# Completion counts for the start-up parameter loads and the per-block embedding gathers in a raw-semaphore CIN and MLP tower kernel

A Trainium2 kernel in raw Bass, reviewed for correctness before it was run.

## The reference

~~~python
import numpy as np
import jax
import jax.numpy as jnp
def _softmax(x, axis=-1):
    return jax.nn.softmax(x, axis=axis)
def _gelu(x):
    return jax.nn.gelu(x, approximate=True)
def _silu(x):
    return jax.nn.silu(x)
def _sigmoid(x):
    return jax.nn.sigmoid(x)
def _layernorm(x, axis=-1, eps=1e-05):
    m = jnp.mean(x, axis=axis, keepdims=True)
    v = jnp.var(x, axis=axis, keepdims=True)
    return (x - m) / jnp.sqrt(v + eps)
def _scatter_add(tgt, idx, src, axis=0):
    return tgt.at[idx].add(src)
def _segment_sum(src, seg, n):
    return jax.ops.segment_sum(src, seg, n)
kernel_name = 'mk_dlrm_tower_d1_rec_r8_0808de'
def setup_inputs(seed: int=0):
    np.random.seed(seed)
    _w = jnp.asarray
    def _rec_inputs():
        import jax
        import jax.numpy as jnp
        _tk = jax.random.key(seed)
        dense_ctx = jax.random.normal(jax.random.fold_in(_tk, 190), (1024, 16), jnp.float32)
        ids = jnp.stack([jax.random.randint(jax.random.fold_in(_tk, 200 + f), (1024,), 0, v, jnp.int32) for f, v in enumerate([1000, 1250, 1250, 125000, 12500, 1000, 125000, 1250, 125000, 1000, 12500, 12500, 125000, 1000, 125000, 1250, 12500, 1000, 1250, 1000, 1250, 1000, 125000, 125000, 1250, 12500, 1250, 1000, 1250, 1000, 1000, 125000, 1000, 125000, 1250, 125000, 12500, 125000, 1000])], axis=1)
        tbl_0 = 0.05 * jax.random.normal(jax.random.fold_in(_tk, 500 + 0), (1000, 16), jnp.float32)
        tbl_1 = 0.05 * jax.random.normal(jax.random.fold_in(_tk, 500 + 1), (1250, 16), jnp.float32)
        tbl_2 = 0.05 * jax.random.normal(jax.random.fold_in(_tk, 500 + 2), (1250, 16), jnp.float32)
        tbl_3 = 0.05 * jax.random.normal(jax.random.fold_in(_tk, 500 + 3), (125000, 16), jnp.float32)
        tbl_4 = 0.05 * jax.random.normal(jax.random.fold_in(_tk, 500 + 4), (12500, 16), jnp.float32)
        tbl_5 = 0.05 * jax.random.normal(jax.random.fold_in(_tk, 500 + 5), (1000, 16), jnp.float32)
        tbl_6 = 0.05 * jax.random.normal(jax.random.fold_in(_tk, 500 + 6), (125000, 16), jnp.float32)
        tbl_7 = 0.05 * jax.random.normal(jax.random.fold_in(_tk, 500 + 7), (1250, 16), jnp.float32)
        tbl_8 = 0.05 * jax.random.normal(jax.random.fold_in(_tk, 500 + 8), (125000, 16), jnp.float32)
        tbl_9 = 0.05 * jax.random.normal(jax.random.fold_in(_tk, 500 + 9), (1000, 16), jnp.float32)
        tbl_10 = 0.05 * jax.random.normal(jax.random.fold_in(_tk, 500 + 10), (12500, 16), jnp.float32)
        tbl_11 = 0.05 * jax.random.normal(jax.random.fold_in(_tk, 500 + 11), (12500, 16), jnp.float32)
        tbl_12 = 0.05 * jax.random.normal(jax.random.fold_in(_tk, 500 + 12), (125000, 16), jnp.float32)
        tbl_13 = 0.05 * jax.random.normal(jax.random.fold_in(_tk, 500 + 13), (1000, 16), jnp.float32)
        tbl_14 = 0.05 * jax.random.normal(jax.random.fold_in(_tk, 500 + 14), (125000, 16), jnp.float32)
        tbl_15 = 0.05 * jax.random.normal(jax.random.fold_in(_tk, 500 + 15), (1250, 16), jnp.float32)
        tbl_16 = 0.05 * jax.random.normal(jax.random.fold_in(_tk, 500 + 16), (12500, 16), jnp.float32)
        tbl_17 = 0.05 * jax.random.normal(jax.random.fold_in(_tk, 500 + 17), (1000, 16), jnp.float32)
        tbl_18 = 0.05 * jax.random.normal(jax.random.fold_in(_tk, 500 + 18), (1250, 16), jnp.float32)
        tbl_19 = 0.05 * jax.random.normal(jax.random.fold_in(_tk, 500 + 19), (1000, 16), jnp.float32)
        tbl_20 = 0.05 * jax.random.normal(jax.random.fold_in(_tk, 500 + 20), (1250, 16), jnp.float32)
        tbl_21 = 0.05 * jax.random.normal(jax.random.fold_in(_tk, 500 + 21), (1000, 16), jnp.float32)
        tbl_22 = 0.05 * jax.random.normal(jax.random.fold_in(_tk, 500 + 22), (125000, 16), jnp.float32)
        tbl_23 = 0.05 * jax.random.normal(jax.random.fold_in(_tk, 500 + 23), (125000, 16), jnp.float32)
        tbl_24 = 0.05 * jax.random.normal(jax.random.fold_in(_tk, 500 + 24), (1250, 16), jnp.float32)
        tbl_25 = 0.05 * jax.random.normal(jax.random.fold_in(_tk, 500 + 25), (12500, 16), jnp.float32)
        tbl_26 = 0.05 * jax.random.normal(jax.random.fold_in(_tk, 500 + 26), (1250, 16), jnp.float32)
        tbl_27 = 0.05 * jax.random.normal(jax.random.fold_in(_tk, 500 + 27), (1000, 16), jnp.float32)
        tbl_28 = 0.05 * jax.random.normal(jax.random.fold_in(_tk, 500 + 28), (1250, 16), jnp.float32)
        tbl_29 = 0.05 * jax.random.normal(jax.random.fold_in(_tk, 500 + 29), (1000, 16), jnp.float32)
        tbl_30 = 0.05 * jax.random.normal(jax.random.fold_in(_tk, 500 + 30), (1000, 16), jnp.float32)
        tbl_31 = 0.05 * jax.random.normal(jax.random.fold_in(_tk, 500 + 31), (125000, 16), jnp.float32)
        tbl_32 = 0.05 * jax.random.normal(jax.random.fold_in(_tk, 500 + 32), (1000, 16), jnp.float32)
        tbl_33 = 0.05 * jax.random.normal(jax.random.fold_in(_tk, 500 + 33), (125000, 16), jnp.float32)
        tbl_34 = 0.05 * jax.random.normal(jax.random.fold_in(_tk, 500 + 34), (1250, 16), jnp.float32)
        tbl_35 = 0.05 * jax.random.normal(jax.random.fold_in(_tk, 500 + 35), (125000, 16), jnp.float32)
        tbl_36 = 0.05 * jax.random.normal(jax.random.fold_in(_tk, 500 + 36), (12500, 16), jnp.float32)
        tbl_37 = 0.05 * jax.random.normal(jax.random.fold_in(_tk, 500 + 37), (125000, 16), jnp.float32)
        tbl_38 = 0.05 * jax.random.normal(jax.random.fold_in(_tk, 500 + 38), (1000, 16), jnp.float32)
        _rk = jax.random.fold_in(_tk, 7)
        W_top1 = 0.0606339 * jax.random.normal(jax.random.fold_in(_tk, 801), (272, 512), jnp.float32)
        W_top2 = 0.0441942 * jax.random.normal(jax.random.fold_in(_tk, 802), (512, 256), jnp.float32)
        W_top3 = 0.0625 * jax.random.normal(jax.random.fold_in(_tk, 803), (256, 1), jnp.float32)
        b_top1 = jnp.zeros((512,), jnp.float32)
        b_top2 = jnp.zeros((256,), jnp.float32)
        return (dense_ctx, ids, tbl_0, tbl_1, tbl_2, tbl_3, tbl_4, tbl_5, tbl_6, tbl_7, tbl_8, tbl_9, tbl_10, tbl_11, tbl_12, tbl_13, tbl_14, tbl_15, tbl_16, tbl_17, tbl_18, tbl_19, tbl_20, tbl_21, tbl_22, tbl_23, tbl_24, tbl_25, tbl_26, tbl_27, tbl_28, tbl_29, tbl_30, tbl_31, tbl_32, tbl_33, tbl_34, tbl_35, tbl_36, tbl_37, tbl_38, W_top1, b_top1, W_top2, b_top2, W_top3)
    dense_ctx, ids, tbl_0, tbl_1, tbl_2, tbl_3, tbl_4, tbl_5, tbl_6, tbl_7, tbl_8, tbl_9, tbl_10, tbl_11, tbl_12, tbl_13, tbl_14, tbl_15, tbl_16, tbl_17, tbl_18, tbl_19, tbl_20, tbl_21, tbl_22, tbl_23, tbl_24, tbl_25, tbl_26, tbl_27, tbl_28, tbl_29, tbl_30, tbl_31, tbl_32, tbl_33, tbl_34, tbl_35, tbl_36, tbl_37, tbl_38, W_top1, b_top1, W_top2, b_top2, W_top3 = _rec_inputs()
    def _L0_rec_setup():
        import jax, jax.numpy as jnp
        import numpy as np
        B, F0, D = (256, 39, 16)
        LAYER_SIZES = [128, 128, 128]
        key = jax.random.key(seed)
        ks = jax.random.split(key, 1 + 2 * len(LAYER_SIZES))
        inputs = jax.random.normal(ks[0], (B, F0, D), dtype=jnp.float32)
        out = {'inputs': inputs}
        field_nums = [F0]
        for i, size in enumerate(LAYER_SIZES):
            fk = field_nums[-1]
            fan_in = F0 * fk
            scale = np.sqrt(2.0 / (fan_in + size)).astype(np.float32)
            out[f'w{i}'] = jax.random.normal(ks[1 + 2 * i], (F0, fk, size), dtype=jnp.float32) * scale
            out[f'b{i}'] = jnp.zeros((size,), dtype=jnp.float32)
            field_nums.append(size // 2)
        return out
    _L0_rec_all = _L0_rec_setup()
    _L0_rec_in = {k: v for k, v in _L0_rec_all.items() if k in ('w0', 'w1', 'w2', 'b0', 'b1', 'b2')}
    del _L0_rec_all
    return {'dense_ctx': dense_ctx, 'ids': ids, 'tbl_0': tbl_0, 'tbl_1': tbl_1, 'tbl_2': tbl_2, 'tbl_3': tbl_3, 'tbl_4': tbl_4, 'tbl_5': tbl_5, 'tbl_6': tbl_6, 'tbl_7': tbl_7, 'tbl_8': tbl_8, 'tbl_9': tbl_9, 'tbl_10': tbl_10, 'tbl_11': tbl_11, 'tbl_12': tbl_12, 'tbl_13': tbl_13, 'tbl_14': tbl_14, 'tbl_15': tbl_15, 'tbl_16': tbl_16, 'tbl_17': tbl_17, 'tbl_18': tbl_18, 'tbl_19': tbl_19, 'tbl_20': tbl_20, 'tbl_21': tbl_21, 'tbl_22': tbl_22, 'tbl_23': tbl_23, 'tbl_24': tbl_24, 'tbl_25': tbl_25, 'tbl_26': tbl_26, 'tbl_27': tbl_27, 'tbl_28': tbl_28, 'tbl_29': tbl_29, 'tbl_30': tbl_30, 'tbl_31': tbl_31, 'tbl_32': tbl_32, 'tbl_33': tbl_33, 'tbl_34': tbl_34, 'tbl_35': tbl_35, 'tbl_36': tbl_36, 'tbl_37': tbl_37, 'tbl_38': tbl_38, 'W_top1': W_top1, 'b_top1': b_top1, 'W_top2': W_top2, 'b_top2': b_top2, 'W_top3': W_top3, 'L0_rec_w0': _L0_rec_in['w0'], 'L0_rec_w1': _L0_rec_in['w1'], 'L0_rec_w2': _L0_rec_in['w2'], 'L0_rec_b0': _L0_rec_in['b0'], 'L0_rec_b1': _L0_rec_in['b1'], 'L0_rec_b2': _L0_rec_in['b2']}
def reference(dense_ctx, ids, tbl_0, tbl_1, tbl_2, tbl_3, tbl_4, tbl_5, tbl_6, tbl_7, tbl_8, tbl_9, tbl_10, tbl_11, tbl_12, tbl_13, tbl_14, tbl_15, tbl_16, tbl_17, tbl_18, tbl_19, tbl_20, tbl_21, tbl_22, tbl_23, tbl_24, tbl_25, tbl_26, tbl_27, tbl_28, tbl_29, tbl_30, tbl_31, tbl_32, tbl_33, tbl_34, tbl_35, tbl_36, tbl_37, tbl_38, W_top1, b_top1, W_top2, b_top2, W_top3, L0_rec_w0, L0_rec_w1, L0_rec_w2, L0_rec_b0, L0_rec_b1, L0_rec_b2):
    import jax
    import jax.numpy as jnp
    def _L0_rec_ref(inputs, w0, w1, w2, b0, b1, b2):
        import jax, jax.numpy as jnp
        import numpy as np
        B, F0, D = (256, 39, 16)
        LAYER_SIZES = [128, 128, 128]
        x0 = inputs
        xk = inputs
        params = [(w0, b0), (w1, b1), (w2, b2)]
        n_layers = len(params)
        direct = []
        for idx, (W, b) in enumerate(params):
            z = jnp.einsum('bhd,bkd,hks->bsd', x0, xk, W) + b[None, :, None]
            z = jax.nn.relu(z)
            if idx != n_layers - 1:
                half = z.shape[1] // 2
                xk = z[:, :half, :]
                direct.append(z[:, half:, :])
            else:
                direct.append(z)
        logit = jnp.sum(jnp.concatenate(direct, axis=1), axis=-1)
        return logit
    e = jnp.stack([tbl_0[ids[:, 0]], tbl_1[ids[:, 1]], tbl_2[ids[:, 2]], tbl_3[ids[:, 3]], tbl_4[ids[:, 4]], tbl_5[ids[:, 5]], tbl_6[ids[:, 6]], tbl_7[ids[:, 7]], tbl_8[ids[:, 8]], tbl_9[ids[:, 9]], tbl_10[ids[:, 10]], tbl_11[ids[:, 11]], tbl_12[ids[:, 12]], tbl_13[ids[:, 13]], tbl_14[ids[:, 14]], tbl_15[ids[:, 15]], tbl_16[ids[:, 16]], tbl_17[ids[:, 17]], tbl_18[ids[:, 18]], tbl_19[ids[:, 19]], tbl_20[ids[:, 20]], tbl_21[ids[:, 21]], tbl_22[ids[:, 22]], tbl_23[ids[:, 23]], tbl_24[ids[:, 24]], tbl_25[ids[:, 25]], tbl_26[ids[:, 26]], tbl_27[ids[:, 27]], tbl_28[ids[:, 28]], tbl_29[ids[:, 29]], tbl_30[ids[:, 30]], tbl_31[ids[:, 31]], tbl_32[ids[:, 32]], tbl_33[ids[:, 33]], tbl_34[ids[:, 34]], tbl_35[ids[:, 35]], tbl_36[ids[:, 36]], tbl_37[ids[:, 37]], tbl_38[ids[:, 38]]], axis=1)
    z = _L0_rec_ref(e, L0_rec_w0, L0_rec_w1, L0_rec_w2, L0_rec_b0, L0_rec_b1, L0_rec_b2)
    z = z.reshape(z.shape[0], -1)
    h = jnp.concatenate([z, dense_ctx], axis=1)
    h = jnp.maximum(h @ W_top1 + b_top1, 0.0)
    h = jnp.maximum(h @ W_top2 + b_top2, 0.0)
    y = h @ W_top3
    return y
_drawn_inputs = setup_inputs
def setup_inputs(seed=0):
    import zlib
    import numpy as np
    out = dict(_drawn_inputs(seed))
    spreads = {'b_top1': (0.0, 2.0),
     'b_top2': (0.0, 2.0),
     'L0_rec_b0': (0.0, 0.339),
     'L0_rec_b1': (0.0, 0.532),
     'L0_rec_b2': (0.0, 0.8)}
    factors = {'tbl_0': 8.0,
     'tbl_1': 8.0,
     'tbl_2': 8.0,
     'tbl_3': 8.0,
     'tbl_4': 8.0,
     'tbl_5': 8.0,
     'tbl_6': 8.0,
     'tbl_7': 8.0,
     'tbl_8': 8.0,
     'tbl_9': 8.0,
     'tbl_10': 8.0,
     'tbl_11': 8.0,
     'tbl_12': 8.0,
     'tbl_13': 8.0,
     'tbl_14': 8.0,
     'tbl_15': 8.0,
     'tbl_16': 8.0,
     'tbl_17': 8.0,
     'tbl_18': 8.0,
     'tbl_19': 8.0,
     'tbl_20': 8.0,
     'tbl_21': 8.0,
     'tbl_22': 8.0,
     'tbl_23': 8.0,
     'tbl_24': 8.0,
     'tbl_25': 8.0,
     'tbl_26': 8.0,
     'tbl_27': 8.0,
     'tbl_28': 8.0,
     'tbl_29': 8.0,
     'tbl_30': 8.0,
     'tbl_31': 8.0,
     'tbl_32': 8.0,
     'tbl_33': 8.0,
     'tbl_34': 8.0,
     'tbl_35': 8.0,
     'tbl_36': 8.0,
     'tbl_37': 8.0,
     'tbl_38': 8.0,
     'L0_rec_w0': 8.0,
     'L0_rec_w1': 6.195,
     'L0_rec_w2': 4.8,
     'dense_ctx': 8.0}
    for name, (base, spread) in spreads.items():
        noise = np.random.default_rng([zlib.crc32(name.encode()), seed]).standard_normal(out[name].shape)
        drawn = base * np.exp(spread * noise) if base else spread * noise
        out[name] = jnp.asarray(drawn.astype(out[name].dtype))
    for name, factor in factors.items():
        out[name] = (out[name] * factor).astype(out[name].dtype)
    return out
~~~

## The kernel before

This version failed with a semaphore race:

~~~text
SemaphoreRace: Activation (I-933) waits for semaphore $105 weights_loaded >= 208, which can be met by SP (I-66) (incremented it to 16), SP (I-67) (incremented it to 32), SP (I-68) (incremented it to 48), SP (I-69) (incremented it to 64), SP (I-70) (incremented it to 80), SP (I-71) (incremented it to 96), SP (I-72) (incremented it to 112), SP (I-73) (incremented it to 128), SP (I-74) (incremented it to 144), SP (I-75) (incremented it to 160), SP (I-76) (incremented it to 176), SP (I-77) (incremented it to 192), SP (I-78) (incremented it to 208) and also by SP (I-67) (incremented it to 32), SP (I-68) (incremented it to 48), SP (I-69) (incremented it to 64), SP (I-70) (incremented it to 80), SP (I-71) (incremented it to 96), SP (I-72) (incremented it to 112), SP (I-73) (incremented it to 128), SP (I-74) (incremented it to 144), SP (I-75) (incremented it to 160), SP (I-76) (incremented it to 176), SP (I-77) (incremented it to 192), SP (I-78) (incremented it to 208), SP (I-79) (incremented it to 224): on hardware the wait may pass after either.
~~~

~~~python
from contextlib import ExitStack
import concourse.bass as bass
from concourse import mybir
F32 = mybir.dt.float32
I32 = mybir.dt.int32
ALU = mybir.AluOpType
ACT = mybir.ActivationFunctionType
AX_X = mybir.AxisListType.X
P = 128
FIELDS = 39
DIM = 16
SHIFTS = FIELDS // 2 + 1
SPC = P // FIELDS
ROWS0 = SPC * FIELDS
CHUNKS0 = -(-SHIFTS // SPC)
XROWS = FIELDS + CHUNKS0 * SPC - 1
UNITS = 128
HALF = UNITS // 2
CHUNKS = (FIELDS + 1) // 2
N = 512
DPT = N // P
TPB = DIM // DPT
PAIRS = CHUNKS // 2
PAIRS0 = -(-CHUNKS0 // 2)
PER_STEP = 2 * PAIRS + PAIRS0
SLOTS = 6
LOADS = 5
CPL = CHUNKS // LOADS
AHEAD = 2
class Tile:
    def __init__(self, first, turn=None):
        self.first, self.turn = first, turn
    def plus(self, n):
        return Tile(self.first + n, self.turn)
    def count(self, each, offset=0):
        fixed = each * self.first + offset
        return fixed if self.turn is None else self.turn * (each * TPB) + fixed
    def blocks(self, each=1, offset=0):
        fixed = each * (self.first // TPB) + offset
        return fixed if self.turn is None else self.turn * each + fixed
    def visits(self, ring, each=1, offset=0):
        fixed = each * (self.first // ring) + offset
        return fixed if self.turn is None else self.turn * (each * TPB // ring) + fixed
def wait(eng, semaphore, value):
    if not isinstance(value, int) or value > 0:
        eng.wait_ge(semaphore, value)
def build_kernel(nc, dense_ctx, ids, tables, W_top1, b_top1, W_top2, b_top2, W_top3,
                 w0, w1, w2, b0, b1, b2, y):
    B = ids.shape[0]
    BLOCKS = B // P
    TILES = BLOCKS * TPB
    CTX = dense_ctx.shape[1]
    T1 = W_top1.shape[1]
    T2 = W_top2.shape[1]
    M1, M2 = T1 // P, T2 // P
    LOOP0 = AHEAD
    TURNS = (TILES - 2 * AHEAD) // TPB
    WEIGHT_LOADS = 13
    x_rows = nc.dram_tensor("x_rows", (TILES, XROWS, N), F32, kind="Internal").ap()
    w0_k = nc.dram_tensor("w0_k", (FIELDS, XROWS, UNITS), F32, kind="Internal").ap()
    w0_h = nc.dram_tensor("w0_h", (XROWS, FIELDS, UNITS), F32, kind="Internal").ap()
    with ExitStack() as ctx:
        def sb(name, shape, dt=F32):
            return ctx.enter_context(nc.sbuf_tensor(name, shape, dt))
        def bank(name):
            return ctx.enter_context(nc.psum_tensor(name, [P, N], F32))
        def sem(name):
            return ctx.enter_context(nc.semaphore(name))
        ident = sb("ident", [P, P])
        w0s = sb("w0s", [P, CHUNKS0, UNITS])
        w1s = sb("w1s", [P, CHUNKS, UNITS])
        w2s = sb("w2s", [P, CHUNKS, UNITS])
        bias = sb("bias", [P, 3])
        bias_t1 = sb("bias_t1", [P, M1])
        bias_t2 = sb("bias_t2", [P, M2])
        wt1 = sb("wt1", [P, 2, T1])
        wt1c = sb("wt1c", [CTX, T1])
        wt2 = sb("wt2", [P, M1, T2])
        wt3 = sb("wt3", [P, M2])
        ctx_rows = sb("ctx_rows", [P, BLOCKS, CTX])
        idx_all = sb("idx_all", [P, BLOCKS, FIELDS], I32)
        idx = sb("idx", [P, FIELDS], I32)
        gathered = sb("gathered", [P, FIELDS, DIM])
        emb = sb("emb", [P, SPC, FIELDS * DIM])
        xt = sb("xt", [FIELDS, 2, N])
        x_shift = sb("x_shift", [ROWS0, CHUNKS0, N])
        x_rep = sb("x_rep", [P, 2, CHUNKS, N])
        prod = sb("prod", [P, SLOTS, 2, N])
        w0a, w0b = (prod[:, slot].rearrange("p a n -> p (a n)")[:, 0:CHUNKS0 * UNITS]
                    .rearrange("p (c s) -> p c s", s=UNITS) for slot in range(2))
        flat = x_rep[:].rearrange("p a c n -> p (a c n)")
        h1 = flat[:, 0:M1 * B].rearrange("p (m n) -> p m n", m=M1)
        h2 = flat[:, M1 * B:(M1 + M2) * B].rearrange("p (m n) -> p m n", m=M2)
        ctx_t = flat[0:CTX, (M1 + M2) * B:(M1 + M2 + 1) * B]
        y_row = flat[0:1, (M1 + M2 + 1) * B:(M1 + M2 + 2) * B]
        direct01 = sb("direct01", [P, TPB, N])
        direct2 = sb("direct2", [P, TPB, N])
        sum01 = sb("sum01", [P, B])
        sum2 = sb("sum2", [P, B])
        z = [bank("z_even"), bank("z_odd")]
        x0_bank = [bank("x0_even"), bank("x0_odd")]
        x1_bank = bank("x1_bank")
        x2_bank = bank("x2_bank")
        mlp = [bank("mlp_even"), bank("mlp_odd")]
        s_w0_ext = sem("w0_extended")
        s_w0_load = sem("w0_loaded")
        s_w0_zero = sem("w0_zeroed")
        s_w0 = sem("w0_ready")
        s_w12_zero = sem("w12_zeroed")
        s_w = sem("weights_loaded")
        s_ident0 = sem("ident_zeroed")
        s_ident = sem("ident_ready")
        s_ids = sem("ids_loaded")
        s_idx = sem("idx_ready")
        s_gather = sem("gather_landed")
        s_emb = sem("emb_ready")
        s_x0 = sem("x0_transposed")
        s_xt = sem("xt_ready")
        s_stored = sem("x_rows_stored")
        s_shift = sem("x_shift_loaded")
        s_rep = [[sem(f"x_rep_loaded_{p}_{g}") for g in range(LOADS)] for p in range(2)]
        s_prod = sem("prod_ready")
        s_used = sem("prod_used")
        s_x1 = sem("x1_ready")
        s_x2 = sem("x2_ready")
        s_d01 = sem("direct01_ready")
        s_d2 = sem("direct2_ready")
        s_sum01 = sem("sum01_ready")
        s_sum2 = sem("sum2_ready")
        s_ctx_t = sem("ctx_transposed")
        s_ctx = sem("ctx_ready")
        s_mm = sem("mlp_bank_full")
        s_act = sem("mlp_bank_read")
        s_out = sem("y_stored")
        def products(t, layer):
            if t.turn is None and t.first < 0:
                return 0
            last = t.turn is None and t.first == TILES - 1
            skipped = PAIRS0 if last and layer == 2 else 0
            return t.count(PER_STEP, PAIRS0 + {1: 0, 0: PAIRS, 2: PAIRS + PAIRS0}[layer] - skipped)
        def first_slot(t, layer):
            return products(Tile(t.first), layer) % SLOTS
        def stage(t, layer):
            if t.turn is None and t.first < 0:
                return 0
            last = t.turn is None and t.first == TILES - 1
            return t.count(3, {1: 1, 0: 2, 2: 3}[layer] - (1 if last and layer == 2 else 0))
        def z_of(t, layer):
            return z[stage(Tile(t.first), layer) % 2]
        def steps(eng, body):
            for t in range(-AHEAD, LOOP0):
                body(Tile(t))
            with eng.Fori(0, TURNS) as turn:
                for k in range(TPB):
                    body(Tile(LOOP0 + k, turn))
            for t in range(LOOP0 + TURNS * TPB, TILES):
                body(Tile(t))
        def has_layers12(t):
            return t.turn is not None or t.first >= 0
        def has_layer0(t):
            return t.turn is not None or -1 <= t.first < TILES - 1
        def has_transposes(t):
            return t.turn is not None or t.first < TILES - AHEAD
        block = ctx.enter_context(nc.Block())
        @block.sync
        def _(sp):
            sp.dma_start(idx_all[:], ids.rearrange("(b p) f -> p b f", p=P)).then_inc(s_ids, 16)
            sp.dma_start(w0_k[:, 0:FIELDS, :], w0).then_inc(s_w0_ext, 16)
            sp.dma_start(w0_k[:, FIELDS:, :], w0[:, 0:XROWS - FIELDS, :]).then_inc(s_w0_ext, 16)
            sp.dma_start(w0_h[0:FIELDS, :, :], w0).then_inc(s_w0_ext, 16)
            sp.dma_start(w0_h[FIELDS:, :, :], w0[0:XROWS - FIELDS, :, :]).then_inc(s_w0_ext, 16)
            sp.wait_ge(s_w0_ext, 64)
            sp.wait_ge(s_w0_zero, 2)
            kf = w0_k.rearrange("h k s -> (h k) s")
            hf = w0_h.rearrange("h k s -> (h k) s")
            for r in range(SPC):
                n = CHUNKS0 - (SPC * (CHUNKS0 - 1) + r >= SHIFTS)
                rows = slice(FIELDS * r, FIELDS * (r + 1))
                sp.dma_start(w0a[rows, 0:n, :], bass.AP(
                    tensor=kf.tensor, offset=r * UNITS,
                    ap=[[(XROWS + 1) * UNITS, FIELDS], [SPC * UNITS, n], [1, UNITS]])).then_inc(s_w0_load, 16)
                c0 = 1 if r == 0 else 0
                sp.dma_start(w0b[rows, c0:n, :], bass.AP(
                    tensor=hf.tensor, offset=(SPC * c0 + r) * FIELDS * UNITS,
                    ap=[[(FIELDS + 1) * UNITS, FIELDS], [SPC * FIELDS * UNITS, n - c0],
                        [1, UNITS]])).then_inc(s_w0_load, 16)
            whole = (CHUNKS - 1) * P
            sp.wait_ge(s_w12_zero, 2)
            for w, ws in ((w1, w1s), (w2, w2s)):
                rows = w.rearrange("h k s -> (h k) s")
                sp.dma_start(ws[:, 0:CHUNKS - 1, :],
                             rows[0:whole].rearrange("(c p) s -> p c s", p=P)).then_inc(s_w, 16)
                sp.dma_start(ws[0:HALF, CHUNKS - 1, :], rows[whole:]).then_inc(s_w, 16)
            for n, b in enumerate((b0, b1, b2)):
                sp.dma_start(bias[:, n:n + 1], b.rearrange("(s a) -> s a", a=1)).then_inc(s_w, 16)
            sp.dma_start(bias_t1[:], b_top1.rearrange("(m p) -> p m", p=P), allow_slow_non_contiguous=True).then_inc(s_w, 16)
            sp.dma_start(bias_t2[:], b_top2.rearrange("(m p) -> p m", p=P), allow_slow_non_contiguous=True).then_inc(s_w, 16)
            sp.dma_start(wt1[:], W_top1[0:2 * P].rearrange("(c p) m -> p c m", p=P)).then_inc(s_w, 16)
            sp.dma_start(wt1c[:], W_top1[2 * P:]).then_inc(s_w, 16)
            sp.dma_start(wt2[:], W_top2.rearrange("(c p) m -> p c m", p=P)).then_inc(s_w, 16)
            sp.dma_start(wt3[:], W_top3.rearrange("(c p) a -> p (c a)", p=P), allow_slow_non_contiguous=True).then_inc(s_w, 16)
            sp.dma_start(ctx_rows[:], dense_ctx.rearrange("(b p) c -> p b c", p=P)).then_inc(s_w, 16)
            def source(row, first, pattern):
                return bass.AP(tensor=row.tensor, offset=row.offset + first * N, ap=pattern)
            def body(t):
                if has_layer0(t):
                    nxt = t.plus(1)
                    par = nxt.first % 2
                    row = x_rows[nxt.count(1)] if nxt.turn is None else x_rows[bass.ds(nxt.count(1), 1)]
                    for g in range(LOADS):
                        if t.turn is not None or t.first >= 1:
                            wait(sp, s_prod, products(t.plus(-1), 2) + (g + 1) * (CPL // 2))
                        for half in range(2):
                            src = source(row, 2 * CPL * g + half, [[0, HALF], [2 * N, CPL], [1, N]])
                            sp.dma_start(x_rep[HALF * half:HALF * (half + 1), par, CPL * g:CPL * (g + 1), :],
                                         src).then_inc(s_rep[par][g], 16)
                if has_transposes(t):
                    nxt = t.plus(AHEAD)
                    row = x_rows[nxt.count(1)] if nxt.turn is None else x_rows[bass.ds(nxt.count(1), 1)]
                    wait(sp, s_xt, nxt.count(1, 1))
                    now = xt[:, nxt.first % 2, :]
                    sp.dma_start(source(row, 0, [[N, FIELDS], [1, N]]), now).then_inc(s_stored, 16)
                    if has_layer0(t):
                        wait(sp, s_prod, products(t, 0) + PAIRS0)
                    sp.dma_start(source(row, FIELDS, [[N, XROWS - FIELDS], [1, N]]),
                                 now[0:XROWS - FIELDS, :]).then_inc(s_stored, 16)
                    wait(sp, s_stored, nxt.count(32, 32))
                    for r in range(SPC):
                        src = source(row, r, [[N, FIELDS], [SPC * N, CHUNKS0], [1, N]])
                        sp.dma_start(x_shift[FIELDS * r:FIELDS * (r + 1), :, :], src).then_inc(s_shift, 16)
            steps(sp, body)
            sp.wait_ge(s_w0_load, 16 * 2 * SPC)
            sp.wait_ge(s_out, 16)
        @block.gpsimd
        def _(pool):
            def gather(b):
                if not isinstance(b, int) or b >= 1:
                    pool.wait_ge(s_emb, b * 1)
                src = idx_all[:, b, :] if isinstance(b, int) else idx_all[:, bass.ds(b, 1), :]
                nc.gpsimd.tensor_copy(idx[:], src).then_inc(s_idx, 1)
                pool.wait_ge(s_idx, b + 1)
                pool.reg_add(landed, landed, 16 * FIELDS)
                for f in range(FIELDS):
                    nc.gpsimd.indirect_dma_start(
                        gathered[:, f, :], None, tables[f],
                        bass.IndirectOffsetOnAxis(ap=idx[:, f:f + 1], axis=0)).then_inc(s_gather, 16)
                pool.wait_ge(s_gather, pool.snap(landed, min_val=16 * FIELDS, max_val=16 * FIELDS * BLOCKS))
            landed = pool.alloc_register("landed")
            pool.reg_mov(landed, 0)
            pool.wait_ge(s_ids, 16)
            gather(0)
            pool.wait_ge(s_ident0, 1)
            nc.gpsimd.affine_select(out=ident[:], in_=ident[:], compare_op=ALU.not_equal, fill=1.0, base=0,
                                    pattern=[[-1, P]], channel_multiplier=1).then_inc(s_ident, 1)
            gather(1)
            with pool.Fori(2, BLOCKS) as b:
                gather(b)
        @block.scalar
        def _(act):
            act.wait_ge(s_w, 16 * WEIGHT_LOADS)
            def relu(out, z_rows, b):
                return nc.scalar.activation(out, z_rows, ACT.Relu, bias=b)
            def body(t):
                if has_transposes(t):
                    nxt = t.plus(AHEAD)
                    if nxt.first % TPB == 0:
                        wait(act, s_gather, nxt.blocks(16 * FIELDS, 16 * FIELDS))
                        wait(act, s_x0, nxt.count(1))
                        nc.scalar.copy(emb[:], gathered[:].rearrange("p f d -> p (f d)").unsqueeze(1)
                                       .to_broadcast([P, SPC, FIELDS * DIM])).then_inc(s_emb, 1)
                    wait(act, s_x0, nxt.count(1, 1))
                    wait(act, s_stored, nxt.count(32, -32))
                    nc.scalar.copy(xt[:, nxt.first % 2, :],
                                   x0_bank[nxt.first % 2][0:FIELDS, :]).then_inc(s_xt, 1)
                if has_layers12(t):
                    zz = z_of(t, 1)
                    wait(act, s_used, products(t, 1) + PAIRS)
                    relu(x2_bank[0:HALF, :], zz[0:HALF, :], bias[0:HALF, 1:2]).then_inc(s_x2, 1)
                    relu(x2_bank[HALF:P, :], zz[0:HALF, :], bias[0:HALF, 1:2]).then_inc(s_x2, 1)
                    if t.first % TPB == 0:
                        wait(act, s_sum01, t.blocks())
                    relu(direct01[HALF:P, t.first % TPB, :], zz[HALF:P, :],
                         bias[HALF:P, 1:2]).then_inc(s_d01, 1)
                if has_layer0(t):
                    nxt = t.plus(1)
                    zz = z_of(t, 0)
                    wait(act, s_used, products(t, 0) + PAIRS0)
                    relu(x1_bank[0:HALF, :], zz[0:HALF, :], bias[0:HALF, 0:1]).then_inc(s_x1, 1)
                    relu(x1_bank[HALF:P, :], zz[0:HALF, :], bias[0:HALF, 0:1]).then_inc(s_x1, 1)
                    if nxt.first % TPB == 0:
                        wait(act, s_sum01, nxt.blocks())
                    relu(direct01[0:HALF, nxt.first % TPB, :], zz[HALF:P, :],
                         bias[HALF:P, 0:1]).then_inc(s_d01, 1)
                if has_layers12(t):
                    zz = z_of(t, 2)
                    wait(act, s_used, products(t, 2) + PAIRS)
                    if t.first % TPB == 0:
                        wait(act, s_sum2, t.blocks())
                    relu(direct2[:, t.first % TPB, :], zz[:], bias[:, 2:3]).then_inc(s_d2, 1)
            steps(act, body)
            act.wait_ge(s_ctx_t, 1)
            for half in range(B // N):
                nc.scalar.copy(ctx_t[:, half * N:(half + 1) * N], mlp[half][0:CTX, :]).then_inc(s_ctx, 1)
            n = 0
            for half in range(B // N):
                for m in range(M1):
                    act.wait_ge(s_mm, n + 1)
                    relu(h1[:, m, half * N:(half + 1) * N], mlp[n % 2][:], bias_t1[:, m:m + 1]).then_inc(s_act, 1)
                    n += 1
                for m in range(M2):
                    act.wait_ge(s_mm, n + 1)
                    relu(h2[:, m, half * N:(half + 1) * N], mlp[n % 2][:], bias_t2[:, m:m + 1]).then_inc(s_act, 1)
                    n += 1
                act.wait_ge(s_mm, n + 1)
                nc.scalar.copy(y_row[:, half * N:(half + 1) * N], mlp[n % 2][0:1, :]).then_inc(s_act, 1)
                n += 1
            act.wait_ge(s_act, n)
            act.dma_start(y.rearrange("b a -> a b"), y_row).then_inc(s_out, 16)
            act.wait_ge(s_out, 16)
        @block.vector
        def _(dve):
            for w in (w0a, w0b):
                nc.vector.memset(w, 0.0).then_inc(s_w0_zero, 1)
            for w in (w1s, w2s):
                nc.vector.memset(w[HALF:P, CHUNKS - 1, :], 0.0).then_inc(s_w12_zero, 1)
            nc.vector.memset(ident[:], 0.0).then_inc(s_ident0, 1)
            dve.wait_ge(s_w0_load, 16 * 2 * SPC)
            nc.vector.tensor_tensor(w0s[0:ROWS0], w0a[0:ROWS0], w0b[0:ROWS0], ALU.add).then_inc(s_w0, 1)
            dve.wait_ge(s_w0, 1)
            def product(t, layer, j, xk, x0, rows):
                slot = (first_slot(t, layer) + j) % SLOTS
                wait(dve, s_used, products(t, layer) + (j + 1 - SLOTS))
                width = x0.shape[1]
                nc.vector.tensor_tensor(prod[0:rows, slot, 0:width, :],
                                        xk[0:rows, :].unsqueeze(1).to_broadcast([rows, width, N]),
                                        x0, ALU.mult).then_inc(s_prod, 1)
            def layer12(t, layer, xk, pairs):
                par = t.first % 2
                for j in pairs:
                    if layer == 1 and (2 * j) % CPL == 0:
                        g = 2 * j // CPL
                        dve.wait_ge(s_rep[par][g], t.visits(2, 32, 32))
                    product(t, layer, j, xk, x_rep[:, par, 2 * j:2 * j + 2, :], P)
            def add_dims(out, direct, t, done):
                b = t.blocks()
                cols = out[:, b * P:(b + 1) * P] if t.turn is None else out[:, bass.ds(b * P, P)]
                nc.vector.tensor_reduce(cols, direct[:].rearrange("p t (d b) -> p b (t d)", d=DPT),
                                        AX_X, ALU.add).then_inc(done, 1)
            def body(t):
                if has_layers12(t):
                    dve.wait_ge(s_x1, t.count(2, 2))
                    layer12(t, 1, x1_bank, range(PAIRS))
                if has_layer0(t):
                    nxt = t.plus(1)
                    dve.wait_ge(s_xt, nxt.count(1, 1))
                    dve.wait_ge(s_shift, nxt.count(16 * SPC, 16 * SPC))
                    for j in range(PAIRS0):
                        c = slice(2 * j, min(2 * j + 2, CHUNKS0))
                        product(t, 0, j, x0_bank[nxt.first % 2], x_shift[:, c, :], ROWS0)
                if has_layers12(t):
                    dve.wait_ge(s_x2, t.count(2, 2))
                    layer12(t, 2, x2_bank, range(3))
                    if t.first % TPB == TPB - 1:
                        dve.wait_ge(s_d01, t.count(2, 2))
                        add_dims(sum01, direct01, t, s_sum01)
                    layer12(t, 2, x2_bank, range(3, PAIRS))
                    if t.first % TPB == TPB - 1:
                        dve.wait_ge(s_d2, t.count(1, 1))
                        add_dims(sum2, direct2, t, s_sum2)
            steps(dve, body)
        @block.tensor
        def _(pe):
            pe.wait_ge(s_ident, 1)
            pe.wait_ge(s_w0, 1)
            pe.wait_ge(s_w, 16 * WEIGHT_LOADS)
            def layer(t, which, weights, rows, j, chunks, last):
                zz = z_of(t, which)
                pe.wait_ge(s_prod, products(t, which) + (j + 1))
                slot = (first_slot(t, which) + j) % SLOTS
                for i, c in enumerate(chunks):
                    mm = nc.tensor.matmul(zz[:], weights[0:rows, c, :], prod[0:rows, slot, i, :],
                                          start=(c == 0), stop=(c == last))
                mm.then_inc(s_used, 1)
            def body(t):
                if has_layers12(t):
                    wait(pe, s_d01, t.count(2, 1))
                    for j in range(PAIRS // 2):
                        layer(t, 1, w1s, P, j, (2 * j, 2 * j + 1), CHUNKS - 1)
                if has_transposes(t):
                    nxt = t.plus(AHEAD)
                    if nxt.first % TPB == 0:
                        wait(pe, s_emb, nxt.blocks(1, 1))
                    wait(pe, s_prod, products(t.plus(-1), 0) + PAIRS0 if has_layers12(t) else 0)
                    out = x0_bank[nxt.first % 2]
                    for i in range(DPT):
                        d = nxt.first % TPB * DPT + i
                        rows = emb[:].rearrange("p r (f d) -> p (r f) d", d=DIM)[:, :, d]
                        mm = nc.tensor.transpose(out[0:ROWS0, i * P:(i + 1) * P], rows, ident[:])
                    mm.then_inc(s_x0, 1)
                if has_layers12(t):
                    for j in range(PAIRS // 2, PAIRS):
                        layer(t, 1, w1s, P, j, (2 * j, 2 * j + 1), CHUNKS - 1)
                if has_layer0(t):
                    if has_layers12(t):
                        wait(pe, s_d2, t.count(1))
                    for j in range(PAIRS0):
                        layer(t, 0, w0s, ROWS0, j, range(2 * j, min(2 * j + 2, CHUNKS0)), CHUNKS0 - 1)
                if has_layers12(t):
                    if has_layer0(t):
                        wait(pe, s_d01, t.count(2, 2))
                    else:
                        wait(pe, s_d2, t.count(1))
                    for j in range(PAIRS):
                        layer(t, 2, w2s, P, j, (2 * j, 2 * j + 1), CHUNKS - 1)
            steps(pe, body)
            for b in range(BLOCKS):
                mm = nc.tensor.transpose(mlp[b * P // N][0:CTX, b * P % N:b * P % N + P], ctx_rows[:, b, :], ident[:])
            mm.then_inc(s_ctx_t, 1)
            pe.wait_ge(s_ctx, 2)
            pe.wait_ge(s_sum01, BLOCKS)
            pe.wait_ge(s_sum2, BLOCKS)
            n = 0
            for half in range(B // N):
                cols = slice(half * N, (half + 1) * N)
                for m in range(M1):
                    pe.wait_ge(s_act, n - 1) if n >= 2 else None
                    units = slice(m * P, (m + 1) * P)
                    nc.tensor.matmul(mlp[n % 2][:], wt1[:, 0, units], sum01[:, cols], start=True, stop=False)
                    nc.tensor.matmul(mlp[n % 2][:], wt1[:, 1, units], sum2[:, cols], start=False, stop=False)
                    nc.tensor.matmul(mlp[n % 2][:], wt1c[:, units], ctx_t[:, cols], start=False,
                                     stop=True).then_inc(s_mm, 1)
                    n += 1
                h1_done = n
                for m in range(M2):
                    pe.wait_ge(s_act, h1_done)
                    for c in range(M1):
                        mm = nc.tensor.matmul(mlp[n % 2][:], wt2[:, c, m * P:(m + 1) * P], h1[:, c, cols],
                                              start=(c == 0), stop=(c == M1 - 1))
                    mm.then_inc(s_mm, 1)
                    n += 1
                pe.wait_ge(s_act, n)
                for c in range(M2):
                    mm = nc.tensor.matmul(mlp[n % 2][0:1, :], wt3[:, c:c + 1], h2[:, c, cols],
                                          start=(c == 0), stop=(c == M2 - 1))
                mm.then_inc(s_mm, 1)
                n += 1
def kernel(**inputs):
    import numpy as np
    import concourse.bacc as bacc
    from concourse.bass_utils import run_bass_kernel_spmd
    tables = [f"tbl_{f}" for f in range(FIELDS)]
    rest = ["W_top1", "b_top1", "W_top2", "b_top2", "W_top3",
            "L0_rec_w0", "L0_rec_w1", "L0_rec_w2", "L0_rec_b0", "L0_rec_b1", "L0_rec_b2"]
    nc = bacc.Bacc("TRN2", target_bir_lowering=False, num_devices=1)
    arrays, aps = {}, {}
    for name in ["dense_ctx", "ids"] + tables + rest:
        a = np.ascontiguousarray(inputs[name])
        arrays["in_" + name] = a
        aps[name] = nc.dram_tensor("in_" + name, a.shape, mybir.dt.from_np(a.dtype), kind="ExternalInput").ap()
    y = nc.dram_tensor("y", (inputs["ids"].shape[0], 1), F32, kind="ExternalOutput").ap()
    build_kernel(nc, aps["dense_ctx"], aps["ids"], [aps[t] for t in tables], *[aps[n] for n in rest], y)
    result = run_bass_kernel_spmd(nc, [arrays], core_ids=[0])
    return result.results[0]["y"]
~~~

## The change

The kernel gathers 39 embedding fields per batch block, runs three compressed-interaction layers as elementwise products followed by matmuls, and finishes with a three-layer MLP. This version sets the count that ScalarE and TensorE wait on for the parameter loads to the number of DMAs issued on `s_w`. It also makes the gather waits of blocks 0 and 1 plain constants. The `landed` register starts at two blocks' worth and is advanced only inside the GpSimd loop.

~~~diff
--- before.py
+++ after.py
@@ -54,9 +54,9 @@
     T2 = W_top2.shape[1]
     M1, M2 = T1 // P, T2 // P
     LOOP0 = AHEAD
     TURNS = (TILES - 2 * AHEAD) // TPB
-    WEIGHT_LOADS = 13
+    WEIGHT_LOADS = 14
     x_rows = nc.dram_tensor("x_rows", (TILES, XROWS, N), F32, kind="Internal").ap()
     w0_k = nc.dram_tensor("w0_k", (FIELDS, XROWS, UNITS), F32, kind="Internal").ap()
     w0_h = nc.dram_tensor("w0_h", (XROWS, FIELDS, UNITS), F32, kind="Internal").ap()
     with ExitStack() as ctx:
@@ -238,16 +238,18 @@
                     pool.wait_ge(s_emb, b * 1)
                 src = idx_all[:, b, :] if isinstance(b, int) else idx_all[:, bass.ds(b, 1), :]
                 nc.gpsimd.tensor_copy(idx[:], src).then_inc(s_idx, 1)
                 pool.wait_ge(s_idx, b + 1)
-                pool.reg_add(landed, landed, 16 * FIELDS)
+                if not isinstance(b, int):
+                    pool.reg_add(landed, landed, 16 * FIELDS)
                 for f in range(FIELDS):
                     nc.gpsimd.indirect_dma_start(
                         gathered[:, f, :], None, tables[f],
                         bass.IndirectOffsetOnAxis(ap=idx[:, f:f + 1], axis=0)).then_inc(s_gather, 16)
-                pool.wait_ge(s_gather, pool.snap(landed, min_val=16 * FIELDS, max_val=16 * FIELDS * BLOCKS))
+                pool.wait_ge(s_gather, 16 * FIELDS * (b + 1) if isinstance(b, int) else
+                             pool.snap(landed, min_val=16 * FIELDS, max_val=16 * FIELDS * BLOCKS))
             landed = pool.alloc_register("landed")
-            pool.reg_mov(landed, 0)
+            pool.reg_mov(landed, 2 * 16 * FIELDS)
             pool.wait_ge(s_ids, 16)
             gather(0)
             pool.wait_ge(s_ident0, 1)
             nc.gpsimd.affine_select(out=ident[:], in_=ident[:], compare_op=ALU.not_equal, fill=1.0, base=0,
~~~

## The check

The check is the build for the chip, then a run in the instruction-level simulator with its race detector on. The run must end, and the outputs must be finite and agree with the reference within bounds. The ways it can end:

A. it passes
B. a data race: two accesses to the same memory (SBUF, PSUM or DRAM) that nothing orders, a PSUM bank conflict among them
C. a semaphore race: a wait that different increments can meet, or an increment or clear that is not ordered with a wait and can change what the wait sees
D. deadlock or hang: instructions wait on each other for ever, whether the build finds the cycle, the simulator stops, or the run times out
E. NaN or inf turns up in an output or on the way
F. wrong values: finite, but they differ from the reference by more than the check allows
G. a read of memory that was never written or still holds another tile's data, or an access out of bounds
H. the build refuses the kernel: no space, an operand or instruction that the hardware rules do not allow, or a check of the builder such as low-precision accumulation
I. the chip stops the program with an error

## The review, before the run

**Parameter loads (`s_w`).** SP issues 2×2 for w1/w2, 3 biases, `bias_t1`, `bias_t2`, `wt1`, `wt1c`, `wt2`, `wt3` and `ctx_rows`, which is 4+3+2+1+1+1+1+1 = 14. `WEIGHT_LOADS = 14` gives a wait of 224, the full total, so no subset of increments can meet it. ScalarE and TensorE both use the constant. The zeroing of `w[HALF:P, CHUNKS - 1, :]` reaches TensorE through `s_w12_zero`, SP and `s_w`.

**Gather counts (`s_gather`).** Each block adds 39×16 = 624. Blocks 0 and 1 wait for 624 and 1248. `reg_mov(landed, 2 * 16 * FIELDS)` is 1248, and the first loop trip (b=2) adds 624 to give 1872 = 624×3. The last trip gives 4992, the stated `max_val`. `snap` is taken after `reg_add` on every trip. ScalarE waits for 624×(block+1), and block+1's gathers start only after `pool.wait_ge(s_emb, b * 1)`, which follows that wait. `idx` is rewritten only after the full count.

**Other DMA semaphores.**
- `s_w0_ext`: 4 DMAs, wait 64. `s_w0_load`: 6 DMAs, wait 96.
- `s_stored`: two per tile, and SP waits `nxt.count(32, 32)` before the next tile, so ScalarE's `nxt.count(32, -32)` has one possible set of increments.
- `s_shift`: 48 per tile. The next tile's loads follow `products(t, 0) + PAIRS0`, hence DVE's wait.
- `s_rep[par][g]`: 32 per visit. The next visit waits for layer 2's pairs over that group, 2(g+1) of them, covering chunks 0..4g+3.

**Product ring.** Per step there are 10+4+10 = 24 products, with 4 before tile 0. Tile 31 starts layer 2 at 758 and ends at 768, which equals 4+31×24+20. A turn covers 96 products, a multiple of 6, so static slots hold. Reuse waits on product i−6 through `s_used`. Slots 0 and 1 alias `w0a`/`w0b`, and `dve.wait_ge(s_w0, 1)` separates them.

**PSUM.** Eight banks are used.
- `z` alternates by stage. A turn is 12 stages, so parity holds.
- Layer 1 waits for `s_d01` at 2t+1 (layer 0 of step t−1), layer 0 for `s_d2` at t, and layer 2 for `s_d01` at 2t+2. At t=31 layer 0 is missing, so layer 2 waits for `s_d2` at 31. Each names the last reader of that bank.
- `x0_bank` is read by ScalarE, then by DVE after `s_xt`. TensorE rewrites it after `products(t.plus(-1), 0) + PAIRS0`.
- `x1_bank` and `x2_bank` are rewritten only after `s_used` shows that the older DVE reads ended.
- MLP banks reuse after `s_act` n−1. Context transposes are followed by `s_ctx` 2.

**SBUF reuse.** `xt` waits for the stores of two tiles back. `emb` waits for all earlier transposes. `direct01` and `direct2` wait on the block sums. `h1`, `h2`, `ctx_t` and `y_row` alias `x_rep`, but ScalarE has already waited for product 768, so the DVE reads are over.

**Liveness.** ScalarE writes `x1` before its `s_sum01` wait, and DVE takes that sum after three layer-2 pairs, so the pipeline moves at block edges. SP's wait on step t's layer 0 needs only loads made at step t−1. No cycle was found.

**Layout and numerics.** Shifts 0..19 over 39 fields cover each unordered pair once; `w0b` skips shift 0 and shift 20 is zeroed. The largest x row read is 2+38+18 = 56+2 = 58 < 59. Chunk 19's upper half reads row 39, which is stored and meets zero weights. `prod` rows 0:117 match the weight rows. The output order, layer 0 half, layer 1 half, layer 2, context, matches `W_top1`. All arithmetic is fp32. DVE takes at most one tensor input from PSUM, as the Trainium skill's PSUM page requires.

**Least trusted place.** The register-held waits inside the loops, `pool.snap(landed, ...)` above all. They worked out exactly on paper, but most of the steady state lies past the point where the earlier version stopped.

A 0.81, B 0.05, C 0.04, D 0.03, E 0.01, F 0.03, G 0.01, H 0.01, I 0.01

Forecast: A

## The result

The version passed the check.

## Why

**Parameter loads.** SP issues fourteen DMAs on `s_w`. Four carry w1 and w2, three the layer biases and two `bias_t1` and `bias_t2`; five more carry `wt1`, `wt1c`, `wt2`, `wt3` and `ctx_rows`. The earlier run decides this point. It rejected a wait for 208 because SP's I-66 to I-78 could meet it, and so could I-67 to I-79 without I-66. With `WEIGHT_LOADS = 14` the wait is 224, the whole total, so every load must have landed. A value of 15 would ask for 240, which nothing supplies, and ScalarE and TensorE would wait for ever (not run).

**Gather counts.** A block adds 39 × 16 = 624. Blocks 0 and 1 wait for 624 and 1248 by `16 * FIELDS * (b + 1)`. `pool.reg_mov(landed, 2 * 16 * FIELDS)` holds 1248. The first loop trip, b = 2, adds 624 and waits for 1872. The sixth, b = 7, reaches 4992.

The two possible errors in `landed` do not cost the same. Too high a start, such as three blocks' worth, makes the first trip wait for 2496 when only 1872 has been issued, and Pool itself would have to issue the rest, so it hangs (not run). Too low a start weakens Pool's own wait, but the reuse of `gathered` is still guarded. `pool.wait_ge(s_emb, b * 1)` follows ScalarE's copy of block b−1, and that copy follows `wait(act, s_gather, nxt.blocks(16 * FIELDS, 16 * FIELDS))`, a full count.

**Product ring.** DVE waits for `products(t, layer) + (j + 1 - SLOTS)` on `s_used` before it refills a slot. A turn makes 4 × 24 = 96 products. Since 96 is a multiple of 6, the slot numbers fixed at build time stay right on every turn. With `SLOTS = 5`, 96 leaves a remainder of 1. A product early in a later turn would then use another slot than its wait covers (not run).

**Layer banks.** The two `z` banks alternate by stage, and a turn has 12 stages, so the parity repeats.
- Layer 1 waits for `s_d01` at 2t+1, the last read of layer 0 of step t−1.
- Layer 0 waits for `s_d2` at t.
- Layer 2 waits for `s_d01` at 2t+2.
- Tile 31 has no layer 0, and the `else` branch waits for `s_d2` at 31 instead.

**Buffers used twice.**
- `xt` is rewritten after `nxt.count(32, -32)`, which covers the stores of all tiles up to two back.
- `w0a` and `w0b` lie in product slots 0 and 1, and `dve.wait_ge(s_w0, 1)` follows the last read of them.
- `h1`, `h2`, `ctx_t` and `y_row` lie in `x_rep`. ScalarE's last layer-2 wait asks for 758 + 10 = 768 products used, so DVE has finished with `x_rep`.

**Values.** `x_shift` reads at most row 2 + 18 + 38 = 58, and `XROWS` is 59. Chunk 19's upper half reads row 39, which is stored and meets weights set to zero.

**What stays open.** Two edits were made together. The message shown demands only the first. By hand count the older register form also gave 624, 1248 and 1872, so nothing shown tells whether the second edit was needed. The numerical margin against the reference is not shown either.

## On a chip

The pass does not settle timing or the accuracy of fp32 matmuls and activations on silicon, and no chip run is shown. The Trainium skill's PSUM page says that two engines on one bank and quadrant at once raise an error there; by the code's waits each bank here passes from one engine to the next, which rests on the code and on the simulator pass.

## The review in hindsight

The forecast was right. The deciding steps were counting fourteen DMAs on `s_w`, so that 224 is the complete total, and following `landed` from 1248 to 1872 and on to 4992.

One place is weaker than it looks.

The review names "`pool.snap(landed, ...)` above all" as the place to trust least, without saying which way an error there would matter. `pool.wait_ge(s_emb, b * 1)` together with ScalarE's own `s_gather` wait already protects `gathered` if the register is too low. A value that is too high would hang the kernel. One that is low by part of a block would let different sets of gathers meet Pool's wait, the kind of fault the earlier version had (neither was run).

## What to carry to other kernels

When one semaphore collects several independent DMAs, count the DMAs issued on it, loop trips included (here ten `then_inc` lines issue fourteen), and check that the wait asks for the total of all that can have been issued by then, leaving out only those issued after their engine has waited for all the counted ones. The Trainium skill's DMA page says that the engines of a transfer finish independently, so a smaller value does not tell which data has landed. When part of a running count moves from a register to constants, recompute the register's start value and its first and last trip. Check too-high and too-low errors separately, since another wait may already cover one of them.
